# A change to a kernel

A Trainium2 kernel in raw Bass. Each change is traced through the code before it is run; then its result is given, and at the end why.

## The inputs

From the reference program:

~~~python
kernel_name = 'mk_recurrent_d1_jaxref_r8_e57d2d'
~~~

The reference program's inputs, by name, type and shape:

~~~text
L0_attn_x: float32 [1, 1024, 256]
L0_attn_Wq: float32 [256, 256]
L0_attn_Wk: float32 [256, 256]
L0_attn_Wv: float32 [256, 256]
L0_attn_Wo: float32 [256, 256]
L0_attn_lambda_q1: float32 [16]
L0_attn_lambda_k1: float32 [16]
L0_attn_lambda_q2: float32 [16]
L0_attn_lambda_k2: float32 [16]
L0_attn_g: float32 [32]
L0_ffn_gate_w: float32 [16, 256]
L0_ffn_expert_bias: float32 [16]
L0_ffn_w1: float32 [16, 256, 176]
L0_ffn_w2: float32 [16, 176, 256]
L0_ffn_w3: float32 [16, 256, 176]
L0_ffn_sw1: float32 [256, 352]
L0_ffn_sw2: float32 [352, 256]
L0_ffn_sw3: float32 [256, 352]
~~~

## The kernel

This version passes the check below. Parts that the changes do not touch are left out, as marked.

~~~python
import math
from contextlib import ExitStack
import concourse.bass as bass
from concourse import mybir
F32 = mybir.dt.float32
F32R = mybir.dt.float32r
BF16 = mybir.dt.bfloat16
ALU = mybir.AluOpType
ACT = mybir.ActivationFunctionType
X = mybir.AxisListType.X
P = 128
BANK = 512
T = 1024
E = 256
NT = T // P
KH = E // P
HEADS = 8
D = 16
DV = 2 * D
HALVES = 2
TH = T // HALVES
HH = HEADS // HALVES
EXPERTS, GROUPS, TOPK, TOPG = 16, 4, 4, 2
PER_GROUP = EXPERTS // GROUPS
INTER = 176
SHARED = 2 * INTER
ROUTED = EXPERTS * INTER
Q = P // EXPERTS
RTILES = INTER // Q
SH_SIZES = [P, P, SHARED - 2 * P]
SHT = len(SH_SIZES)
UNITS = SHT + RTILES
LAMBDA_INIT = 0.8 - 0.6 * math.exp(-0.3 * 12)
EPS = 1e-5
BIG = 3.0e38
Q_PART = [0, 0, 1, 1, 0, 2]
K_PART = [0, 1, 0, 1, 2, 0]
STACK = len(Q_PART) * D
STACK_DMAS = 16 * 2 * len(Q_PART)
ORDER = [7, 0, 6, 1, 5, 2, 4, 3]
STEPS = HH * NT
GROUP_OF = [1 + (ORDER[s % NT] >= 4) for s in range(STEPS)]
FIRST_GROUP = [sum(GROUP_OF[:s]) for s in range(STEPS)]
GPH = sum(GROUP_OF)
PIECES = 6
CHUNKS = PIECES * (UNITS + 1)
PHASES = STEPS + 2
LEAD = 12
def chunks_after(gap):
    if gap < 0:
        return range(0, LEAD)
    n = 4 * PHASES
    return range(LEAD + gap * (CHUNKS - LEAD) // n, LEAD + (gap + 1) * (CHUNKS - LEAD) // n)
def size_of(k):
    return SH_SIZES[k] if k < SHT else P
B_ACC, B_UP, B_GATE, B_SCORE, B_TRANS, B_OUT = 0, 2, 3, 4, 6, 7
CREDIT = 2
def build(nc, x, wq, wk, wv, wo, lq1, lk1, lq2, lk2, g, gate_w, bias, w1, w2, w3, sw1, sw2, sw3, out):
    ctx = ExitStack()
    with ctx:
        def sb(name, shape, dt=F32):
            return ctx.enter_context(nc.sbuf_tensor(name, shape, dt))
        def sem(name):
            return ctx.enter_context(nc.semaphore(name))
        qk_parts = nc.dram_tensor("qk_parts", [2, 3, E, T], BF16, kind="Internal").ap()
        xn_hi = sb("xn_hi", [P, KH, T], F32R)
        xn_lo = sb("xn_lo", [P, KH, T], F32R)
        w13 = sb("w13", [P, 2 * KH, ROUTED + SHARED])
        w2r = sb("w2r", [P, UNITS, E])
        wraw = sb("wraw", [P, 4, KH, E])
        w_ring = sb("w_ring", [P, 2, 2, 2 * KH, P], F32R)
        w2_ring = sb("w2_ring", [P, 2, 2, E], F32R)
        v_all = sb("v_all", [P, NT, E])
        v_hi = sb("v_hi", [P, NT, P], F32R)
        v_lo = sb("v_lo", [P, NT, P], F32R)
        cwb = sb("cwb", [P, T])
        cw_half = sb("cw_half", [P, TH])
        qs = sb("qs", [P, 2, 2, T], BF16)
        ks = sb("ks", [P, 2, 2, T], BF16)
        probs = sb("probs", [P, 2, 2, T])
        at_hi = sb("at_hi", [P, 2, BANK], F32R)
        at_lo = sb("at_lo", [P, 2, BANK], F32R)
        hid = sb("hid", [P, TH])
        h_hi = sb("h_hi", [P, 2, TH], F32R)
        h_lo = sb("h_lo", [P, 2, TH], F32R)
        ot = sb("ot", [P, HALVES, T])
        gate = sb("gate", [P, NT, E])
        ident = sb("ident", [P, P])
        ident_bf = sb("ident_bf", [P, P], BF16)
        causal = sb("causal", [P, P], BF16)
        lower16 = sb("lower16", [P, EXPERTS, EXPERTS])
        negmax = sb("negmax", [P, 4, 2])
        coef = sb("coef", [P, 4, 2])
        sums = sb("sums", [P, 2, HALVES, STEPS])
        gcol = sb("gcol", [P, 2])
        gw_raw = sb("gw_raw", [EXPERTS, E])
        gwt = sb("gwt", [P, 2, KH, EXPERTS], F32R)
        bias_b = sb("bias_b", [P, EXPERTS])
        lams = sb("lams", [P, 4, D])
        lam_t = sb("lam_t", [P, 8])
        stats = sb("stats", [P, NT, 6])
        mv = sb("mv", [P, NT, 2])
        ln_t = sb("ln_t", [P, 4, NT])
        small = sb("small", [P, 8, NT * EXPERTS])
        ps = ctx.enter_context(nc.psum_tensor("ps", [P, 8 * BANK], F32))
        def bank(b, n=1, rows=P):
            return ps[0:rows, b * BANK:(b + n) * BANK]
        xt = probs[:, 0].rearrange("p c (i e) -> p (c i) e", e=E)
        rank_a = probs[:, 1, 0].bitcast(BF16)
        rank_b = probs[:, 1, 1].bitcast(BF16)
        cw_rep = probs[:, 0, 0].rearrange("p (i r) -> p i r", r=P)
        resid = cwb[:, :].rearrange("p (s n) -> p s n", n=BANK)
        lg_t = hid
        stage = [t[:, :, :].rearrange("p a b -> p (a b)").bitcast(BF16)[:, 0:3 * T].rearrange("p (a t) -> p a t", a=3)
                 for t in (ot, gate)]
        sel_g = small[:, 0, 0:NT * GROUPS].rearrange("p (i a) -> p i a", a=GROUPS)
        def table(n):
            return small[:, n].rearrange("p (i e) -> p i e", e=EXPERTS)
        s_x1, s_wqkv, s_gatew, s_vecs, s_sh, s_w13, s_w2, s_wo = map(
            sem, ["x_in", "wqkv_in", "gate_in", "vecs_in", "shared_in", "w13_in", "w2_in", "wo_in"])
        s_x = [s_x1, sem("x_in_2")]
        s_const = sem("const_made")
        s_link_v, s_link_p, s_link_a = sem("vector_link"), sem("pool_link"), sem("scalar_link")
        s_var, s_std, s_xn, s_xt, s_xhi, s_xlo = map(
            sem, ["var_ready", "std_ready", "xn_ready", "xn_transposed", "xn_hi_ready", "xn_lo_ready"])
# ... lines 126 to 134 left out
        s_w13hi, s_w13lo, s_w2hi, s_w2lo = map(sem, ["w13_hi_split", "w13_lo_split", "w2_hi_split", "w2_lo_split"])
        s_a, s_b, s_th, s_u, s_uc, s_h, s_hhi, s_hlo, s_down = map(
            sem, ["w1_product", "w3_product", "tanh_ready", "silu_ready", "weighted_ready", "hidden_ready",
                  "hidden_hi", "hidden_lo", "down_done"])
# ... lines 139 to 157 left out
        def three(pe_out, a_hi, a_lo, b_hi, b_lo, first, last, skip=False):
            nc.tensor.matmul(pe_out, a_hi, b_hi, start=first, stop=False, skip_group_check=skip)
            nc.tensor.matmul(pe_out, a_hi, b_lo, start=False, stop=False, skip_group_check=skip)
            return nc.tensor.matmul(pe_out, a_lo, b_hi, start=False, stop=last, skip_group_check=skip)
        def proj_w(slot, part, kh):
            return w_ring[:, slot, part].rearrange("p m n -> p (m n)")[:, kh * E:(kh + 1) * E]
        def raw_tile(k):
            if k < SHT:
                return w13[:, :, ROUTED + k * P:ROUTED + k * P + size_of(k)]
            return w13[:, :, 0:ROUTED].rearrange("p m (e h) -> p m e h", h=INTER)[:, :, :, (k - SHT) * Q:(k - SHT + 1) * Q]
        def ring_tile(k, part, dt=None):
            t = w_ring[:, k % 2, part, :, 0:size_of(k)]
            t = t if dt is None else t.bitcast(dt)
            return t if k < SHT else t.rearrange("p m (e q) -> p m e q", q=Q)
        def w2_index(k):
            return k
        block = ctx.enter_context(nc.Block())
        @block.sync
        def _(sp):
# ... lines 177 to 180 left out
            for n, w in enumerate((wq, wk, wv)):
                sp.dma_start(wraw[:, n], w.rearrange("(k p) e -> p k e", p=P)).then_inc(s_wqkv, 16)
            for n, v in enumerate((lq1, lk1, lq2, lk2)):
                sp.dma_start(lams[:, n], v.rearrange("(o d) -> o d", o=1).to_broadcast([P, D])).then_inc(s_vecs, 16)
            sp.dma_start(bias_b[:, :], bias.rearrange("(o d) -> o d", o=1).to_broadcast([P, EXPERTS])).then_inc(s_vecs, 16)
            for n in range(HH):
                sp.dma_start(gcol[n * DV:(n + 1) * DV, 0:1], g.rearrange("(d o) -> d o", o=1)).then_inc(s_vecs, 16)
# ... lines 188 to 195 left out
            for e in range(EXPERTS):
                sp.dma_start(w2r[e * Q:(e + 1) * Q, SHT:, :], w2[e].rearrange("(j q) d -> q j d", q=Q)).then_inc(s_w2, 16)
            sp.dma_start(wraw[:, 3], wo.rearrange("(k p) e -> p k e", p=P)).then_inc(s_wo, 16)
            for n in range(4):
                sp.wait_ge(s_parts, 2 * n + 2)
# ... lines 201 to 205 left out
            with sp.Fori(0, HALVES) as hf:
                for a in range(HH):
                    sp.wait_ge(s_score, hf * (2 * STEPS) + (2 * NT * (a - 1) + CREDIT + 2 * NT))
                    for n in range(2):
                        stack = (qs, ks)[n]
                        for r, part in enumerate((Q_PART, K_PART)[n]):
                            row = ((n * 3 + part) * HALVES) * HH + a
                            sp.dma_start(stack[r * D:(r + 1) * D, a % 2],
                                         rows[bass.ds(hf * HH + row, 1)].rearrange("o d c t -> (o d) c t")).then_inc(s_stack[a % 2], 16)
            sp.wait_ge(s_fps, 1)
            sp.dma_start(x_again, xv).then_inc(s_xre, 16)
# ... lines 217 to 221 left out
        def _(pe):
# ... lines 223 to 289 left out
            with pe.Fori(0, HALVES) as hf:
                u0 = hf * UNITS
                n0 = hf * STEPS
                def piece(q):
                    k, r = divmod(q, PIECES)
                    if r < 2:
                        if k == UNITS:
                            return
                        m = size_of(k)
                        if r == 0:
                            pe.wait_ge(s_w13hi, u0 + (k + 1 + CREDIT))
                            pe.wait_ge(s_w13lo, u0 + (k + 1 + CREDIT))
                            pe.wait_ge(s_u, u0 + (k + CREDIT))
                        else:
                            pe.wait_ge(s_h, u0 + (k + CREDIT))
                        for kh in range(KH):
                            last = three(bank(B_UP + r, rows=m), w_ring[:, k % 2, 0, r * KH + kh, 0:m],
                                         w_ring[:, k % 2, 1, r * KH + kh, 0:m], xn_hi[:, kh, bass.ds(hf * TH, TH)],
                                         xn_lo[:, kh, bass.ds(hf * TH, TH)], kh == 0, kh == KH - 1)
                        last.then_inc((s_a, s_b)[r], 1)
                        return
                    k, i, m = k - 1, r - 2, size_of(k - 1)
                    if k < 0:
                        return
                    if i == 0:
                        pe.wait_ge(s_hhi, u0 + (k + 1 + CREDIT))
                        pe.wait_ge(s_hlo, u0 + (k + 1 + CREDIT))
                        pe.wait_ge(s_w2hi, u0 + (k + 1 + CREDIT))
                        pe.wait_ge(s_w2lo, u0 + (k + 1 + CREDIT))
                        if k == 0:
                            pe.wait_ge(s_accfree, hf + 1)
                    at = B_ACC * BANK + i * E
                    last = three(ps[:, at:at + E], h_hi[0:m, k % 2, i * P:(i + 1) * P], h_lo[0:m, k % 2, i * P:(i + 1) * P],
                                 w2_ring[0:m, k % 2, 0], w2_ring[0:m, k % 2, 1], k == 0 and i % 2 == 0, k == UNITS - 1, skip=True)
                    if i == 3:
                        last.then_inc(s_down, 1)
                def scores(s, c):
                    a, i = s // NT, ORDER[s % NT]
                    if c == 0 and s % NT == 0:
                        pe.wait_ge(s_stack[a % 2], hf * (HH // 2 * STACK_DMAS) + STACK_DMAS * (a // 2 + 1))
                    behind = 1 if (i < 4 and c == 1) else 0
                    pe.wait_ge(s_prob, n0 * 2 + (2 * s + c - behind + CREDIT))
                    w = (i + 1) * P
                    q = qs[0:STACK, a % 2, c, i * P:(i + 1) * P]
                    at = (B_SCORE + (c if i < 4 else 0)) * BANK
                    for lo in range(0, w, BANK):
                        hi = min(lo + BANK, w)
                        diagonal = hi == w
                        nc.tensor.matmul(ps[:, at + lo:at + hi], q, ks[0:STACK, a % 2, c, lo:hi], start=True, stop=not diagonal)
                        if diagonal:
                            last = nc.tensor.matmul(ps[:, at + w - P:at + w], ident_bf[:, :], causal[:, :], start=False, stop=True)
                    last.then_inc(s_score, 1)
                def transposes(s, grp):
                    if not 0 <= s < STEPS or grp >= GROUP_OF[s]:
                        return
                    i = ORDER[s % NT]
                    gi = FIRST_GROUP[s] + grp
                    if grp == 0:
                        pe.wait_ge(s_comb, n0 + (s + 1 + CREDIT))
                    pe.wait_ge(s_atlo, hf * GPH + (gi + CREDIT))
                    for j in range(4 * grp, min(4 * grp + 4, i + 1)):
                        last = nc.tensor.transpose(ps[:, B_TRANS * BANK + (j % 4) * P:B_TRANS * BANK + (j % 4 + 1) * P],
                                                   probs[:, s % 2, 0, j * P:(j + 1) * P], ident[:, :])
                    last.then_inc(s_trans, 1)
                def values(s, grp):
                    if not 0 <= s < STEPS or grp >= GROUP_OF[s]:
                        return
                    a, i = s // NT, ORDER[s % NT]
                    gi = FIRST_GROUP[s] + grp
                    if s == 0 and grp == 0:
                        pe.wait_ge(s_vhi, hf + 1)
                        pe.wait_ge(s_vlo, hf + 1)
                    if grp == 0:
                        pe.wait_ge(s_oev, n0 + (s + CREDIT))
                    pe.wait_ge(s_athi, hf * GPH + (gi + 1 + CREDIT))
                    pe.wait_ge(s_atlo, hf * GPH + (gi + 1 + CREDIT))
                    for j in range(4 * grp, min(4 * grp + 4, i + 1)):
                        last = three(ps[0:DV, B_OUT * BANK:B_OUT * BANK + P], v_hi[:, j, a * DV:(a + 1) * DV], v_lo[:, j, a * DV:(a + 1) * DV],
                                     at_hi[:, gi % 2, (j % 4) * P:(j % 4 + 1) * P], at_lo[:, gi % 2, (j % 4) * P:(j % 4 + 1) * P],
                                     j == 0, j == i)
                    last.then_inc(s_pv, 1)
                for gap in range(-1, 4 * PHASES):
                    p, sub = divmod(gap, 4)
                    if gap >= 0 and sub == 0:
                        if p < STEPS:
                            scores(p, 0)
                        values(p - 2, GROUP_OF[p - 2] - 1 if 0 <= p - 2 < STEPS and GROUP_OF[p - 2] == 2 else 9)
                    if gap >= 0 and sub == 1:
                        transposes(p - 1, 0)
                    if gap >= 0 and sub == 2 and p < STEPS:
                        scores(p, 1)
                    if gap >= 0 and sub == 3:
                        transposes(p - 1, 1)
                        values(p - 1, 0)
                    for q in chunks_after(gap):
                        piece(q)
            pe.wait_ge(s_sq, 1)
            for hf in range(HALVES):
                for i in range(NT):
                    at = (4 + hf) * BANK + i * HH
                    last = nc.tensor.matmul(ps[:, at:at + HH], squares[:, hf, i * P:(i + 1) * P], head_ones, start=True, stop=True)
            last.then_inc(s_ss, 1)
            pe.wait_ge(s_frep, 1)
            pe.wait_ge(s_accfree, 3)
            for hf in range(HALVES):
                for i in range(NT):
# ... lines 396 to 411 left out
        def _(act):
            for s in (s_w13hi, s_w2hi, s_th, s_hhi, s_prob, s_athi, s_oev):
                act.sem_inc(s, CREDIT)
            def split_hi(n):
                slot = (0, 1, 0, 1)[n]
                return nc.scalar.activation(w_ring[:, slot, 0].rearrange("p m n -> p (m n)"),
                                            wraw[:, n].rearrange("p k e -> p (k e)"), ACT.Copy)
            act.wait_ge(s_gwt_ps, 1)
            nc.scalar.activation(gwt[:, 0].rearrange("p k e -> p (k e)"), ps[:, 3 * BANK:3 * BANK + KH * EXPERTS], ACT.Copy).then_inc(s_gwt_hi, 1)
            act.wait_ge(s_wqkv, 48)
            split_hi(0).then_inc(s_phi, 1)
# ... lines 423 to 427 left out
            for c in range(2):
                act.wait_ge(s_xt, 4 * c + 4)
                for kh in range(KH):
                    nc.scalar.activation(xn_hi[:, kh, c * TH:(c + 1) * TH], bank(4 + 2 * c + kh), ACT.Copy).then_inc(s_xhi, 1)
            for r in range(8):
                n, c = r // 4, r % 2
# ... lines 434 to 436 left out
                nc.scalar.activation(stage[(r // 2) % 2][:, 0, c * TH:(c + 1) * TH], bank(r % 4), ACT.Copy,
                                     scale=D ** -0.5 if n == 0 else 1.0).then_inc(s_part0, 1)
                if r == 3:
                    act.wait_ge(s_plo, 1)
                    split_hi(2).then_inc(s_phi, 1)
            for c in range(2):
                act.wait_ge(s_lgt, c + 1)
                nc.scalar.activation(lg_t[32 * c:32 * c + EXPERTS, :], bank(4 + c, rows=EXPERTS), ACT.Copy).then_inc(s_lgc, 1)
            act.wait_ge(s_lg, 1)
            nc.scalar.activation(small[:, 1].rearrange("p (b n) -> p b n", b=2), bank(6, 2).rearrange("p (b n) -> p b n", b=2)[:, :, 0:4 * EXPERTS],
                                 ACT.Exp, scale=-1.0).then_inc(s_el, 1)
            for r in range(4):
                act.wait_ge(s_proj, 9 + r)
                nc.scalar.activation(v_all[:, 2 * r:2 * r + 2].rearrange("p i e -> p (i e)"), bank(r % 4), ACT.Copy).then_inc(s_v, 1)
            act.wait_ge(s_cwt, 1)
            nc.scalar.activation(cwb[:, :], bank(4, 2), ACT.Copy).then_inc(s_cwb, 1)
            act.wait_ge(s_v, 4)
            act.wait_ge(s_cwb, 1)
            with act.Fori(0, HALVES) as hf:
                u0 = hf * UNITS
                n0 = hf * STEPS
                def split_w13(k):
                    act.wait_ge(s_b, u0 + (k + 1))
                    nc.scalar.activation(ring_tile(k, 0), raw_tile(k), ACT.Copy).then_inc(s_w13hi, 1)
                def split_w2(k):
                    m = size_of(k)
                    act.wait_ge(s_down, u0 + (k + 1))
                    nc.scalar.activation(w2_ring[0:m, k % 2, 0], w2r[0:m, w2_index(k)], ACT.Copy).then_inc(s_w2hi, 1)
                def piece(q):
                    k, r = divmod(q, PIECES)
                    if k == UNITS:
                        return
                    m = size_of(k)
                    if r == 1:
                        act.wait_ge(s_a, u0 + (k + 1 + CREDIT))
                        act.wait_ge(s_hlo, u0 + (k + CREDIT))
                        nc.scalar.activation(hid[0:m], bank(B_UP, rows=m), ACT.Tanh, scale=0.5).then_inc(s_th, 1)
                    elif r == 3:
                        act.wait_ge(s_h, u0 + (k + 1 + CREDIT))
                        act.wait_ge(s_down, u0 + (k + 1))
                        nc.scalar.activation(h_hi[0:m, k % 2], hid[0:m], ACT.Copy).then_inc(s_hhi, 1)
                    elif r == 4 and k + 1 < UNITS:
                        split_w13(k + 1)
                    elif r == 5 and k + 1 < UNITS:
                        split_w2(k + 1)
                def exponentials(s, c):
                    i = ORDER[s % NT]
                    w = (i + 1) * P
                    at = (B_SCORE + (c if i < 4 else 0)) * BANK
                    act.wait_ge(s_negmax, n0 * 2 + (2 * s + c + 1))
                    if c == 0:
                        act.wait_ge(s_trans, hf * GPH + (FIRST_GROUP[s - 1] + 1 if s else 1 - 0))
                    nc.scalar.activation(probs[:, s % 2, c, 0:w], ps[:, at:at + w], ACT.Exp, bias=negmax[:, s % 4, c:c + 1],
                                         accum_out=sums[:, c, bass.ds(hf, 1), s]).then_inc(s_prob, 1)
                def copy_trans(s, grp):
                    if not 0 <= s < STEPS or grp >= GROUP_OF[s]:
                        return
                    gi = FIRST_GROUP[s] + grp
                    w = min(BANK, (ORDER[s % NT] + 1 - 4 * grp) * P)
                    act.wait_ge(s_trans, hf * GPH + (gi + 2))
                    act.wait_ge(s_pv, hf * GPH + (gi + 1))
                    nc.scalar.activation(at_hi[:, gi % 2, 0:w], ps[:, B_TRANS * BANK:B_TRANS * BANK + w], ACT.Copy).then_inc(s_athi, 1)
                def copy_out(s):
                    if not 0 <= s < STEPS:
                        return
                    a, i = s // NT, ORDER[s % NT]
                    act.wait_ge(s_pv, hf * GPH + (FIRST_GROUP[s] + GROUP_OF[s] + CREDIT))
                    nc.scalar.activation(ot[a * DV:(a + 1) * DV, bass.ds(hf, 1), i * P:(i + 1) * P].rearrange("p o t -> p (o t)"),
                                         ps[0:DV, B_OUT * BANK:B_OUT * BANK + P], ACT.Copy).then_inc(s_oev, 1)
                act.wait_ge(s_pv, hf * GPH + CREDIT)
                nc.scalar.activation(v_hi[:, :, :], v_all[:, :, bass.ds(hf * P, P)], ACT.Copy).then_inc(s_vhi, 1)
                act.wait_ge(s_uc, hf * RTILES + 1)
                nc.scalar.activation(cw_half[:, :], cwb[:, bass.ds(hf * TH, TH)], ACT.Copy).then_inc(s_cwhalf, 1)
                act.wait_ge(s_sh, 64)
                split_w13(0)
                split_w2(0)
                for gap in range(-1, 4 * PHASES):
                    p, sub = divmod(gap, 4)
                    if gap >= 0 and sub == 0:
                        if p < STEPS:
                            exponentials(p, 0)
                        copy_trans(p - 2, 1)
                    if gap >= 0 and sub == 1:
                        copy_trans(p - 1, 0)
                        copy_out(p - 2)
                    if gap >= 0 and sub == 2 and p < STEPS:
                        exponentials(p, 1)
                    for q in chunks_after(gap):
                        if q == PIECES * (SHT - 1) + 4:
                            act.wait_ge(s_w13, 64)
                            act.wait_ge(s_w2, 256)
                        piece(q)
                act.wait_ge(s_down, u0 + (UNITS + CREDIT))
                act.wait_ge(s_trans, hf * GPH + (GPH + 1))
                nc.scalar.activation(probs[:, 0, 0], bank(B_ACC, 2), ACT.Tanh, scale=0.5).then_inc(s_accth, 1)
            act.wait_ge(s_oev, HALVES * STEPS + CREDIT)
            act.wait_ge(s_fac, 1)
            nc.scalar.activation(squares[:, :, :], ot[:, :, :], ACT.Square).then_inc(s_sq, 1)
            act.wait_ge(s_wo, 16)
            act.wait_ge(s_b, HALVES * UNITS + CREDIT)
            split_hi(3).then_inc(s_wohi, 1)
            act.wait_ge(s_fac, 2)
            nc.scalar.activation(fac[:, 2], fac[:, 1], ACT.Sqrt).then_inc(s_sdf, 1)
            for hf in range(HALVES):
                act.wait_ge(s_on, hf + 1)
                nc.scalar.activation(xn_hi[:, hf], normed[:, hf], ACT.Copy).then_inc(s_onhi, 1)
        @block.vector
        def _(dve):
            links = [0]
            def link(ins):
                links[0] += 1
                ins.then_inc(s_link_v, 1)
                dve.wait_ge(s_link_v, links[0])
            for s in (s_u, s_h, s_comb, s_atlo):
                dve.sem_inc(s, CREDIT)
            dve.sem_inc(s_accfree, 1)
# ... lines 553 to 559 left out
            link(last)
            nc.vector.tensor_scalar(ln_t[:, 0], mv[:, :, 1], EPS, None, ALU.add).then_inc(s_var, 1)
            dve.wait_ge(s_std, 1)
            link(nc.vector.reciprocal(ln_t[:, 1], ln_t[:, 1]))
# ... lines 564 to 567 left out
            for i in range(NT):
                nc.vector.tensor_scalar(xt[:, i], xt[:, i], mv[:, i, 0:1], ln_t[:, 1, i:i + 1], ALU.subtract, ALU.mult).then_inc(s_xn, 1)
            dve.wait_ge(s_vecs, 144)
            for n in range(2):
# ... lines 572 to 574 left out
            dve.wait_ge(s_edot, 1)
            nc.vector.scalar_tensor_tensor(lam_t[:, 4:5], lam_t[:, 3:4], -LAMBDA_INIT, lam_t[:, 2:3], ALU.add, ALU.subtract).then_inc(s_lam, 1)
            nc.vector.tensor_scalar(gcol[:, 1:2], gcol[:, 0:1], 1.0 - LAMBDA_INIT, None, ALU.mult).then_inc(s_lam, 1)
            dve.wait_ge(s_gwt_hi, 1)
            nc.vector.tensor_tensor(gwt[:, 1].rearrange("p k e -> p (k e)"), ps[:, 3 * BANK:3 * BANK + KH * EXPERTS],
                                    gwt[:, 0].bitcast(F32).rearrange("p k e -> p (k e)"), ALU.subtract).then_inc(s_gwt, 1)
            for r in range(4):
                c, kh = r // 2, r % 2
                dve.wait_ge(s_xhi, r + 1)
                nc.vector.tensor_tensor(xn_lo[:, kh, c * TH:(c + 1) * TH], bank(4 + r),
                                        xn_hi[:, kh, c * TH:(c + 1) * TH].bitcast(F32), ALU.subtract).then_inc(s_xlo, 1)
            for r in range(8):
                n, c = r // 4, r % 2
# ... lines 588 to 591 left out
                link(nc.vector.tensor_copy(st[:, 1, at], resid[:, r % 2]))
                nc.vector.tensor_tensor(st[:, 2, at], resid[:, r % 2], st[:, 1, at], ALU.subtract).then_inc(s_parts, 1)
            sig, sc, masked, sel = table(2), table(3), table(4), table(5)
            dve.wait_ge(s_el, 1)
# ... lines 596 to 600 left out
            dve.wait_ge(s_const, 2)
            def rank(out, values, n, tmp_a, tmp_b, tile0, tiles):
                shape = [P, tiles, n, n]
                mine = values[:, tile0:tile0 + tiles].rearrange("p i (e o) -> p i e o", o=1).to_broadcast(shape)
                theirs = values[:, tile0:tile0 + tiles].rearrange("p i (o e) -> p i o e", o=1).to_broadcast(shape)
                lower = lower16[:, 0:n, 0:n].rearrange("p (o e) f -> p o e f", o=1).to_broadcast(shape)
                a = tmp_a[:, 0:tiles * n * n].rearrange("p (i e f) -> p i e f", e=n, f=n)
                b = tmp_b[:, 0:tiles * n * n].rearrange("p (i e f) -> p i e f", e=n, f=n)
                link(nc.vector.tensor_tensor(a, theirs, mine, ALU.is_gt))
                link(nc.vector.tensor_tensor(b, theirs, mine, ALU.is_ge))
                link(nc.vector.tensor_tensor(b, b, lower, ALU.mult))
                link(nc.vector.tensor_tensor(a, a, b, ALU.max))
                link(nc.vector.tensor_reduce(out[:, tile0:tile0 + tiles], a, axis=X, op=ALU.add))
            rank(sel_g, gmax, GROUPS, rank_a, rank_b, 0, NT)
            link(nc.vector.tensor_scalar(small[:, 0, 0:NT * GROUPS], small[:, 0, 0:NT * GROUPS], float(TOPG), None, ALU.is_lt))
            link(nc.vector.tensor_scalar(small[:, 6, 0:NT * GROUPS], small[:, 0, 0:NT * GROUPS], 1.0, BIG, ALU.subtract, ALU.mult))
            def by_expert(t):
                return t.rearrange("p (i a o) -> p (i a) o", a=GROUPS, o=1).to_broadcast([P, NT * GROUPS, PER_GROUP])
            m3 = small[:, 4].rearrange("p (i e) -> p i e", e=PER_GROUP)
            link(nc.vector.tensor_tensor(m3, small[:, 3].rearrange("p (i e) -> p i e", e=PER_GROUP), by_expert(small[:, 0, 0:NT * GROUPS]), ALU.mult))
            link(nc.vector.tensor_tensor(m3, m3, by_expert(small[:, 6, 0:NT * GROUPS]), ALU.add))
            rank(sel, masked, EXPERTS, rank_a, rank_b, 0, NT)
            link(nc.vector.tensor_scalar(small[:, 5], small[:, 5], float(TOPK), None, ALU.is_lt))
            link(nc.vector.tensor_tensor(small[:, 5], small[:, 5], small[:, 2], ALU.mult))
            link(nc.vector.tensor_reduce(small[:, 7, 0:NT], sel, axis=X, op=ALU.add))
            link(nc.vector.reciprocal(small[:, 7, NT:2 * NT], small[:, 7, 0:NT]))
            link(nc.vector.tensor_scalar(small[:, 7, NT:2 * NT], small[:, 7, NT:2 * NT], 0.5, None, ALU.mult))
            link(nc.vector.tensor_tensor(sel, sel, small[:, 7, NT:2 * NT].rearrange("p (i o) -> p i o", o=1).to_broadcast([P, NT, EXPERTS]), ALU.mult))
            nc.vector.tensor_copy(cw_rep.rearrange("p i (e q) -> p (i e) q", q=Q),
                                  small[:, 5].rearrange("p (n o) -> p n o", o=1).to_broadcast([P, NT * EXPERTS, Q])).then_inc(s_cwrep, 1)
            dve.wait_ge(s_lam, 2)
            with dve.Fori(0, HALVES) as hf:
                u0 = hf * UNITS
                n0 = hf * STEPS
                def piece(q):
                    k, r = divmod(q, PIECES)
                    if k == UNITS:
                        return
                    m = size_of(k)
                    if r == 1:
                        dve.wait_ge(s_th, u0 + (k + 1 + CREDIT))
                        nc.vector.scalar_tensor_tensor(hid[0:m], hid[0:m], 1.0, bank(B_UP, rows=m), ALU.add, ALU.mult).then_inc(s_u, 1)
                    elif r == 2:
                        dve.wait_ge(s_b, u0 + (k + 1 + CREDIT))
                        if k < SHT:
                            dve.wait_ge(s_u, u0 + (k + 1 + CREDIT))
                            nc.vector.scalar_tensor_tensor(hid[0:m], hid[0:m], 0.5, bank(B_GATE, rows=m), ALU.mult, ALU.mult).then_inc(s_h, 1)
                        else:
                            dve.wait_ge(s_uc, hf * RTILES + (k - SHT + 2))
                            nc.vector.tensor_tensor(hid[0:m], hid[0:m], bank(B_GATE, rows=m), ALU.mult).then_inc(s_h, 1)
                def maxima(s, c):
                    i = ORDER[s % NT]
                    w = (i + 1) * P
                    at = (B_SCORE + (c if i < 4 else 0)) * BANK
                    dve.wait_ge(s_score, n0 * 2 + (2 * s + c + 1 + CREDIT + 2 * NT))
                    nc.vector.tensor_reduce(negmax[:, s % 4, c:c + 1], ps[:, at:at + w], axis=X, op=ALU.max, negate=True).then_inc(s_negmax, 1)
                def combine(s):
                    if not 0 <= s < STEPS:
                        return
                    w = (ORDER[s % NT] + 1) * P
                    r2, cf = coef[:, s % 4, 0:1], coef[:, s % 4, 1:2]
                    dve.wait_ge(s_prob, n0 * 2 + (2 * s + 2 + CREDIT))
                    nc.vector.reciprocal(r2, sums[:, 1, bass.ds(hf, 1), s]).then_inc(s_chain, 1)
                    dve.wait_ge(s_chain, n0 * 2 + (2 * s + 1))
                    nc.vector.tensor_scalar(cf, r2, sums[:, 0, bass.ds(hf, 1), s], lam_t[:, 4:5], ALU.mult, ALU.mult).then_inc(s_chain, 1)
                    dve.wait_ge(s_chain, n0 * 2 + (2 * s + 2))
                    nc.vector.scalar_tensor_tensor(probs[:, s % 2, 0, 0:w], probs[:, s % 2, 1, 0:w], cf, probs[:, s % 2, 0, 0:w],
                                                   ALU.mult, ALU.add).then_inc(s_comb, 1)
                def copy_trans(s, grp):
                    if not 0 <= s < STEPS or grp >= GROUP_OF[s]:
                        return
                    gi = FIRST_GROUP[s] + grp
                    w = min(BANK, (ORDER[s % NT] + 1 - 4 * grp) * P)
                    dve.wait_ge(s_athi, hf * GPH + (gi + 1 + CREDIT))
                    nc.vector.tensor_tensor(at_lo[:, gi % 2, 0:w], ps[:, B_TRANS * BANK:B_TRANS * BANK + w],
                                            at_hi[:, gi % 2, 0:w].bitcast(F32), ALU.subtract).then_inc(s_atlo, 1)
                dve.wait_ge(s_vhi, hf + 1)
                nc.vector.tensor_tensor(v_lo[:, :, :], v_all[:, :, bass.ds(hf * P, P)], v_hi[:, :, :].bitcast(F32), ALU.subtract).then_inc(s_vlo, 1)
                for gap in range(-1, 4 * PHASES):
                    p, sub = divmod(gap, 4)
                    if gap >= 0 and sub == 0:
                        combine(p - 1)
                        if p < STEPS:
                            maxima(p, 0)
                        copy_trans(p - 2, 1)
                    if gap >= 0 and sub == 1:
                        copy_trans(p - 1, 0)
                    if gap >= 0 and sub == 2 and p < STEPS:
                        maxima(p, 1)
                    for q in chunks_after(gap):
                        piece(q)
                dve.wait_ge(s_accth, hf + 1)
                nc.vector.scalar_tensor_tensor(gate[:, bass.ds(hf * 4, 4)].rearrange("p i e -> p (i e)"), probs[:, 0, 0], 1.0, bank(B_ACC, 2),
                                               ALU.add, ALU.mult).then_inc(s_accfree, 1)
            dve.wait_ge(s_w13lo, HALVES * UNITS + CREDIT)
            dve.wait_ge(s_w13hi, HALVES * UNITS + CREDIT)
            link(nc.vector.memset(head_ones, 0.0))
            for n in range(HH):
                last = nc.vector.memset(tail[n * DV:(n + 1) * DV, 10496 + n:10497 + n], 1.0 / DV)
            last.then_inc(s_fac, 1)
            l1 = sums[:, 0].rearrange("p f (h i) -> p f h i", i=NT)
            link(nc.vector.tensor_tensor(fac[:, 0], l1, l1, ALU.mult))
            dve.wait_ge(s_ss, 1)
            for hf in range(HALVES):
                for pos, i in enumerate(ORDER):
                    src = ps[:, (4 + hf) * BANK + i * HH:(4 + hf) * BANK + (i + 1) * HH]
                    last = nc.vector.scalar_tensor_tensor(fac[:, 1, hf, :, pos], fac[:, 0, hf, :, pos], EPS, src, ALU.mult, ALU.add)
            last.then_inc(s_fac, 1)
            dve.wait_ge(s_sdf, 1)
            link(nc.vector.reciprocal(fac[:, 2], fac[:, 2]))
            link(nc.vector.tensor_tensor(fac[:, 3], fac[:, 2], fac[:, 2], ALU.mult))
            link(nc.vector.tensor_tensor(fac[:, 3], fac[:, 3], fac[:, 1], ALU.mult))
            link(nc.vector.tensor_scalar(fac[:, 3], fac[:, 3], -0.5, 1.5, ALU.mult, ALU.add))
            link(nc.vector.tensor_tensor(fac[:, 2], fac[:, 2], fac[:, 3], ALU.mult))
            for pos, i in enumerate(ORDER):
                last = nc.vector.tensor_copy(frep[:, i], fac[:, 2, :, :, pos].rearrange("p f h -> p (f h)").rearrange("p (h o) -> p h o", o=1)
# ... lines 717 to 719 left out
            for hf in range(HALVES):
                nc.vector.scalar_tensor_tensor(normed[:, hf], ot[:, hf], gcol[:, 1:2], bank(2 * hf, 2), ALU.mult, ALU.mult).then_inc(s_on, 1)
            for hf in range(HALVES):
                dve.wait_ge(s_onhi, hf + 1)
                nc.vector.tensor_tensor(xn_lo[:, hf], normed[:, hf], xn_hi[:, hf].bitcast(F32), ALU.subtract).then_inc(s_onlo, 1)
            dve.wait_ge(s_xre, 16)
            for r in range(4):
# ... lines 727 to 729 left out
                for i in (2 * r, 2 * r + 1):
                    nc.vector.scalar_tensor_tensor(result[:, i], result[:, i], 0.5, x_again[:, i], ALU.mult, ALU.add).then_inc(s_res, 1)
        @block.gpsimd
        def _(pool):
            links = [0]
            def link(ins):
                links[0] += 1
                ins.then_inc(s_link_p, 1)
                pool.wait_ge(s_link_p, links[0])
            for s in (s_w13lo, s_w2lo, s_hlo):
                pool.sem_inc(s, CREDIT)
# ... lines 741 to 753 left out
            def split_lo(n):
                slot = (0, 1, 0, 1)[n]
                return pool.tensor_tensor(out=w_ring[:, slot, 1].rearrange("p m n -> p (m n)"), in0=wraw[:, n].rearrange("p k e -> p (k e)"),
                                          in1=w_ring[:, slot, 0].bitcast(F32).rearrange("p m n -> p (m n)"), op=ALU.subtract)
            for n in range(3):
                pool.wait_ge(s_phi, n + 1)
                if n == 2:
                    pool.wait_ge(s_proj, 4)
                split_lo(n).then_inc(s_plo, 1)
            pool.wait_ge(s_v, 4)
            pool.wait_ge(s_cwb, 1)
            with pool.Fori(0, HALVES) as hf:
                u0 = hf * UNITS
                def split_w13(k):
                    pool.wait_ge(s_w13hi, u0 + (k + 1 + CREDIT))
                    pool.tensor_tensor(out=ring_tile(k, 1), in0=raw_tile(k), in1=ring_tile(k, 0, F32), op=ALU.subtract).then_inc(s_w13lo, 1)
                def split_w2(k):
                    m = size_of(k)
                    pool.wait_ge(s_w2hi, u0 + (k + 1 + CREDIT))
                    pool.tensor_tensor(out=w2_ring[0:m, k % 2, 1], in0=w2r[0:m, w2_index(k)], in1=w2_ring[0:m, k % 2, 0].bitcast(F32),
                                       op=ALU.subtract).then_inc(s_w2lo, 1)
                def piece(q):
                    k, r = divmod(q, PIECES)
                    if k == UNITS:
                        return
                    m = size_of(k)
                    if r == 1 and k >= SHT:
                        if k == SHT:
                            pool.wait_ge(s_cwhalf, hf + 1)
                        pool.wait_ge(s_u, u0 + (k + 1 + CREDIT))
                        pool.tensor_tensor(out=hid[:, :], in0=hid[:, :], in1=cw_half[:, :], op=ALU.mult).then_inc(s_uc, 1)
                    elif r == 3:
                        pool.wait_ge(s_hhi, u0 + (k + 1 + CREDIT))
                        pool.tensor_tensor(out=h_lo[0:m, k % 2], in0=hid[0:m], in1=h_hi[0:m, k % 2].bitcast(F32), op=ALU.subtract).then_inc(s_hlo, 1)
                    elif r == 4 and k + 1 < UNITS:
                        split_w13(k + 1)
                    elif r == 5 and k + 1 < UNITS:
                        split_w2(k + 1)
                split_w13(0)
                split_w2(0)
                for q in range(CHUNKS):
                    piece(q)
            pool.wait_ge(s_wohi, 1)
            split_lo(3).then_inc(s_wolo, 1)
_INS = ["L0_attn_x", "L0_attn_Wq", "L0_attn_Wk", "L0_attn_Wv", "L0_attn_Wo", "L0_attn_lambda_q1", "L0_attn_lambda_k1",
        "L0_attn_lambda_q2", "L0_attn_lambda_k2", "L0_attn_g", "L0_ffn_gate_w", "L0_ffn_expert_bias", "L0_ffn_w1",
        "L0_ffn_w2", "L0_ffn_w3", "L0_ffn_sw1", "L0_ffn_sw2", "L0_ffn_sw3"]
def kernel(**inputs):
    import numpy as _np
    import concourse.bacc as _bacc
    from concourse.bass_utils import run_bass_kernel_spmd as _run
    nc = _bacc.Bacc("TRN2", target_bir_lowering=False, num_devices=1)
    arrays, args = {}, []
    for name in _INS:
        a = _np.ascontiguousarray(inputs[name])
        arrays[name] = a
        args.append(nc.dram_tensor(name, a.shape, mybir.dt.from_np(a.dtype), kind="ExternalInput").ap())
    out = nc.dram_tensor("out", (1, T, E), F32, kind="ExternalOutput").ap()
    build(nc, *args, out)
    r = _run(nc, [arrays], core_ids=[0])
    return r.results[0]["out"]
~~~

## The check

Each version is built for the chip and then run in the instruction-level simulator with its race detector on. The run must end, and the outputs must be finite and agree with the reference within bounds. A version can fail by a data race, a semaphore race, a deadlock, NaN or inf, wrong values, a read of memory that it has not written, or a refusal by the build. The simulator fills memory that was never written with NaN and refuses most reads of bytes that still belong to an earlier tile.

## Change 1, to the kernel above

~~~diff
--- before.py
+++ after.py
@@ -80,7 +80,7 @@
         probs = sb("probs", [P, 2, 2, T])
         at_hi = sb("at_hi", [P, 2, BANK], F32R)
         at_lo = sb("at_lo", [P, 2, BANK], F32R)
-        hid = sb("hid", [P, TH])
+        hid = sb("hid", [P, 2, TH])
         h_hi = sb("h_hi", [P, 2, TH], F32R)
         h_lo = sb("h_lo", [P, 2, TH], F32R)
         ot = sb("ot", [P, HALVES, T])
@@ -101,16 +101,16 @@
         stats = sb("stats", [P, NT, 6])
         mv = sb("mv", [P, NT, 2])
         ln_t = sb("ln_t", [P, 4, NT])
-        small = sb("small", [P, 8, NT * EXPERTS])
         ps = ctx.enter_context(nc.psum_tensor("ps", [P, 8 * BANK], F32))
         def bank(b, n=1, rows=P):
             return ps[0:rows, b * BANK:(b + n) * BANK]
+        small = wraw[:, 0:2].rearrange("p n k e -> p (n k e)").rearrange("p (n t) -> p n t", n=8)
         xt = probs[:, 0].rearrange("p c (i e) -> p (c i) e", e=E)
         rank_a = probs[:, 1, 0].bitcast(BF16)
         rank_b = probs[:, 1, 1].bitcast(BF16)
         cw_rep = probs[:, 0, 0].rearrange("p (i r) -> p i r", r=P)
         resid = cwb[:, :].rearrange("p (s n) -> p s n", n=BANK)
-        lg_t = hid
+        lg_t = hid[:, 0]
         stage = [t[:, :, :].rearrange("p a b -> p (a b)").bitcast(BF16)[:, 0:3 * T].rearrange("p (a t) -> p a t", a=3)
                  for t in (ot, gate)]
         sel_g = small[:, 0, 0:NT * GROUPS].rearrange("p (i a) -> p i a", a=GROUPS)
@@ -373,14 +373,15 @@
                     if gap >= 0 and sub == 0:
                         if p < STEPS:
                             scores(p, 0)
-                        values(p - 2, GROUP_OF[p - 2] - 1 if 0 <= p - 2 < STEPS and GROUP_OF[p - 2] == 2 else 9)
+                        values(p - 2, 0)
                     if gap >= 0 and sub == 1:
                         transposes(p - 1, 0)
-                    if gap >= 0 and sub == 2 and p < STEPS:
-                        scores(p, 1)
+                    if gap >= 0 and sub == 2:
+                        if p < STEPS:
+                            scores(p, 1)
+                        values(p - 2, 1)
                     if gap >= 0 and sub == 3:
                         transposes(p - 1, 1)
-                        values(p - 1, 0)
                     for q in chunks_after(gap):
                         piece(q)
             pe.wait_ge(s_sq, 1)
@@ -462,23 +463,28 @@
                     m = size_of(k)
                     act.wait_ge(s_down, u0 + (k + 1))
                     nc.scalar.activation(w2_ring[0:m, k % 2, 0], w2r[0:m, w2_index(k)], ACT.Copy).then_inc(s_w2hi, 1)
+                def high_hidden(k):
+                    if k < 0:
+                        return
+                    m = size_of(k)
+                    act.wait_ge(s_h, u0 + (k + 1 + CREDIT))
+                    act.wait_ge(s_down, u0 + (k + 1))
+                    nc.scalar.activation(h_hi[0:m, k % 2], hid[0:m, k % 2], ACT.Copy).then_inc(s_hhi, 1)
                 def piece(q):
                     k, r = divmod(q, PIECES)
+                    if r == 0:
+                        high_hidden(k - 1)
                     if k == UNITS:
                         return
                     m = size_of(k)
                     if r == 1:
                         act.wait_ge(s_a, u0 + (k + 1 + CREDIT))
-                        act.wait_ge(s_hlo, u0 + (k + CREDIT))
-                        nc.scalar.activation(hid[0:m], bank(B_UP, rows=m), ACT.Tanh, scale=0.5).then_inc(s_th, 1)
+                        act.wait_ge(s_hlo, u0 + (k - 1 + CREDIT))
+                        nc.scalar.activation(hid[0:m, k % 2], bank(B_UP, rows=m), ACT.Tanh, scale=0.5).then_inc(s_th, 1)
                     elif r == 3:
-                        act.wait_ge(s_h, u0 + (k + 1 + CREDIT))
-                        act.wait_ge(s_down, u0 + (k + 1))
-                        nc.scalar.activation(h_hi[0:m, k % 2], hid[0:m], ACT.Copy).then_inc(s_hhi, 1)
-                    elif r == 4 and k + 1 < UNITS:
-                        split_w13(k + 1)
-                    elif r == 5 and k + 1 < UNITS:
-                        split_w2(k + 1)
+                        split_w2(k)
+                    elif r == 4 and k + 2 < UNITS:
+                        split_w13(k + 2)
                 def exponentials(s, c):
                     i = ORDER[s % NT]
                     w = (i + 1) * P
@@ -509,20 +515,21 @@
                 nc.scalar.activation(cw_half[:, :], cwb[:, bass.ds(hf * TH, TH)], ACT.Copy).then_inc(s_cwhalf, 1)
                 act.wait_ge(s_sh, 64)
                 split_w13(0)
-                split_w2(0)
+                split_w13(1)
                 for gap in range(-1, 4 * PHASES):
                     p, sub = divmod(gap, 4)
                     if gap >= 0 and sub == 0:
+                        copy_trans(p - 2, 1)
                         if p < STEPS:
                             exponentials(p, 0)
-                        copy_trans(p - 2, 1)
-                    if gap >= 0 and sub == 1:
+                    if gap >= 0 and sub == 2:
                         copy_trans(p - 1, 0)
+                        if p < STEPS:
+                            exponentials(p, 1)
+                    if gap >= 0 and sub == 3:
                         copy_out(p - 2)
-                    if gap >= 0 and sub == 2 and p < STEPS:
-                        exponentials(p, 1)
                     for q in chunks_after(gap):
-                        if q == PIECES * (SHT - 1) + 4:
+                        if q == PIECES * (SHT - 2) + 4:
                             act.wait_ge(s_w13, 64)
                             act.wait_ge(s_w2, 256)
                         piece(q)
@@ -637,17 +644,17 @@
                     if k == UNITS:
                         return
                     m = size_of(k)
-                    if r == 1:
+                    if r == 2:
                         dve.wait_ge(s_th, u0 + (k + 1 + CREDIT))
-                        nc.vector.scalar_tensor_tensor(hid[0:m], hid[0:m], 1.0, bank(B_UP, rows=m), ALU.add, ALU.mult).then_inc(s_u, 1)
-                    elif r == 2:
+                        nc.vector.scalar_tensor_tensor(hid[0:m, k % 2], hid[0:m, k % 2], 1.0, bank(B_UP, rows=m), ALU.add, ALU.mult).then_inc(s_u, 1)
+                    elif r == 5:
                         dve.wait_ge(s_b, u0 + (k + 1 + CREDIT))
                         if k < SHT:
                             dve.wait_ge(s_u, u0 + (k + 1 + CREDIT))
-                            nc.vector.scalar_tensor_tensor(hid[0:m], hid[0:m], 0.5, bank(B_GATE, rows=m), ALU.mult, ALU.mult).then_inc(s_h, 1)
+                            nc.vector.scalar_tensor_tensor(hid[0:m, k % 2], hid[0:m, k % 2], 0.5, bank(B_GATE, rows=m), ALU.mult, ALU.mult).then_inc(s_h, 1)
                         else:
                             dve.wait_ge(s_uc, hf * RTILES + (k - SHT + 2))
-                            nc.vector.tensor_tensor(hid[0:m], hid[0:m], bank(B_GATE, rows=m), ALU.mult).then_inc(s_h, 1)
+                            nc.vector.tensor_tensor(hid[0:m, k % 2], hid[0:m, k % 2], bank(B_GATE, rows=m), ALU.mult).then_inc(s_h, 1)
                 def maxima(s, c):
                     i = ORDER[s % NT]
                     w = (i + 1) * P
@@ -680,13 +687,13 @@
                     p, sub = divmod(gap, 4)
                     if gap >= 0 and sub == 0:
                         combine(p - 1)
+                        copy_trans(p - 2, 1)
                         if p < STEPS:
                             maxima(p, 0)
-                        copy_trans(p - 2, 1)
-                    if gap >= 0 and sub == 1:
+                    if gap >= 0 and sub == 2:
                         copy_trans(p - 1, 0)
-                    if gap >= 0 and sub == 2 and p < STEPS:
-                        maxima(p, 1)
+                        if p < STEPS:
+                            maxima(p, 1)
                     for q in chunks_after(gap):
                         piece(q)
                 dve.wait_ge(s_accth, hf + 1)
@@ -774,23 +781,24 @@
                                        op=ALU.subtract).then_inc(s_w2lo, 1)
                 def piece(q):
                     k, r = divmod(q, PIECES)
+                    if r == 0 and k > 0:
+                        m = size_of(k - 1)
+                        pool.wait_ge(s_hhi, u0 + (k + CREDIT))
+                        pool.tensor_tensor(out=h_lo[0:m, (k - 1) % 2], in0=hid[0:m, (k - 1) % 2], in1=h_hi[0:m, (k - 1) % 2].bitcast(F32),
+                                           op=ALU.subtract).then_inc(s_hlo, 1)
                     if k == UNITS:
                         return
-                    m = size_of(k)
-                    if r == 1 and k >= SHT:
+                    if r == 2 and k >= SHT:
                         if k == SHT:
                             pool.wait_ge(s_cwhalf, hf + 1)
                         pool.wait_ge(s_u, u0 + (k + 1 + CREDIT))
-                        pool.tensor_tensor(out=hid[:, :], in0=hid[:, :], in1=cw_half[:, :], op=ALU.mult).then_inc(s_uc, 1)
+                        pool.tensor_tensor(out=hid[:, k % 2], in0=hid[:, k % 2], in1=cw_half[:, :], op=ALU.mult).then_inc(s_uc, 1)
                     elif r == 3:
-                        pool.wait_ge(s_hhi, u0 + (k + 1 + CREDIT))
-                        pool.tensor_tensor(out=h_lo[0:m, k % 2], in0=hid[0:m], in1=h_hi[0:m, k % 2].bitcast(F32), op=ALU.subtract).then_inc(s_hlo, 1)
-                    elif r == 4 and k + 1 < UNITS:
-                        split_w13(k + 1)
-                    elif r == 5 and k + 1 < UNITS:
-                        split_w2(k + 1)
+                        split_w2(k)
+                    elif r == 4 and k + 2 < UNITS:
+                        split_w13(k + 2)
                 split_w13(0)
-                split_w2(0)
+                split_w13(1)
                 for q in range(CHUNKS):
                     piece(q)
             pool.wait_ge(s_wohi, 1)
~~~

### Trace

1. The diff, hunk by hunk.
- `hid` becomes [P, 2, TH].
- `small` becomes a view of `wraw[:, 0:2]`; `lg_t` becomes `hid[:, 0]`.
- PE: `values(p-2,0)` at sub 0 and `values(p-2,1)` at sub 2 (bank 7, `s_pv`).
- Scalar pieces: `high_hidden(k-1)` at r=0, a looser `s_hlo` wait, `split_w2(k)` at r=3, `split_w13(k+2)` at r=4.
- Scalar loop: prologue `split_w13(0)`, `split_w13(1)`; `copy_trans`, `exponentials` and `copy_out` reordered; the load wait moves to q=10.
- Vector: u at r=2, h at r=5; `copy_trans` reordered.
- Pool: h_lo(k-1) at r=0, uc at r=2, splits as on Scalar.

2. Space and shape. `hid` grows by 2 KiB per partition and `small` gives back 4 KiB, so the total falls. `wraw[:, 0:2]` holds 2·2·256 = 1024 floats, which is 8·128. Tables 0..3 lie over wq and 4..7 over wk. `hid[0:m, k % 2]` is [m,512], which matches `bank(B_UP, rows=m)`.

3. Can a write to `small` meet a live wq or wk? Readers are `split_hi(0)`, `split_hi(1)`, `split_lo(0)` and `split_lo(1)`. The first printed write is the Exp into `small[:, 1]`, behind `act.wait_ge(s_lg, 1)` and, earlier on Scalar, the eight r trips that consume the q and k projections. Those products use both parts of both ring slots, so both low splits precede them. PE's waits for them are left out, as are the Scalar wait lines of the r loop; right products rest on them. Vector writes the other tables after `s_el`. Vector lines 553 to 559 and 572 to 574, which run earlier, are left out; the printed lines show no earlier user. wv is `wraw[:, 2]` and wo is `wraw[:, 3]`, so neither overlaps.

4. Constants: NT=8, Q=8, RTILES=22, UNITS=25, CHUNKS=156, STEPS=32, PHASES=34, GPH=4·12=48.

5. Is `hid` reused too early? tanh(k) waits `s_hlo >= u0 + k - 1 + 2`. With credit 2, half 0 gives: k=0 needs 1; k=2 needs 3, so h_lo(0) is done; k=10 needs 11, so h_lo(0..8) are done. That is the previous user of the same slot. At half 1, k=0 needs 26, which covers only units 0..23, yet unit 24 also used slot 0. Does h_lo(24) race with this tanh? Scalar ended half 0 with `act.wait_ge(s_down, u0 + (UNITS + CREDIT))`, and PE's down(24) waits `s_hlo >= 27`. So h_lo(24) is finished. k=1 needs 27. Closed.

6. Is `w_ring` overwritten early? `split_w13(k)` waits `s_b >= u0+k+1`. The credit for `s_b` is in left-out lines, but the tail waits `HALVES * UNITS + CREDIT`, so it is 2. Then `split_w13(2)`, at unit 0, needs 3: b(0) done, and w1 of unit 0 precedes it (the TensorE page of the Trainium skill says matmuls complete in program order). Half 1, `split_w13(0)`: 26 covers units 0..23, while slot 0 was unit 24's; the same end-of-half `s_down` wait orders all of unit 24. In half 0 slots 0 and 1 last held projection weights; `act.wait_ge(s_v, 4)` before the loop follows the last projection copies. Counts: 0, 1, then 2..24 from k=0..22, making 25. Pool issues the same sequence, each behind `s_w13hi`.

7. w2 ring. `split_w2(k)` runs for k=0..24, waiting `s_down >= u0+k+1`, so down(k-2) is done. PE's down(k), in chunk unit k+1, waits `s_w2hi` and `s_w2lo` at `k+1+CREDIT`. Is the load wait early enough? q = 6·1+4 = 10 is unit 1, r=4, which issues `split_w13(3)`, the first routed tile; `split_w2(3)` comes later. Units 0..2 are covered by `s_sh` 64.

8. Hidden chain. `high_hidden(k)` waits h(k), and `s_down >= u0+k+1` frees `h_hi[k%2]` from k-2. Pool's h_lo(k-1) waits `s_hhi >= u0+k+2`, which is h_hi(k-1). At chunk unit 25, r=0, both engines handle unit 24 before returning. h(k) on Vector waits `s_u` for k<3 and `s_uc` afterwards, so its own u and Pool's product have landed. B_UP is released by `s_u`, B_GATE by `s_h`.

9. Can the FFN orders lock? Place each op at (unit, r). up(k) r0 needs w13(k), issued at (k-2, 4), and u(k-1) at (k-1, 2). gate(k) r1 needs h(k-1) at (k-1, 5). h_hi then h_lo of k-1 at (k, 0). tanh r1 needs up(k) r0 and h_lo(k-2) at (k-1, 0). u r2, uc r2. down(k-1) r2 needs h_hi and h_lo at r0 and w2(k-1) at (k-1, 3). `split_w13(k+2)` r4 needs gate(k) r1. h(k) r5 needs gate(k) and uc. Every dependency points earlier or to a same-slot producer without a return edge. In the prologue, `split_w13(1)` in half 0 needs `s_b` 2, which the credit supplies.

10. Attention order at phase p. Sub 0: scores(p,0) needs exp(p-1,1), from p-1 sub 2. Scalar does copy_trans(p-2,1), needing transposes(p-2,1) from p-1 sub 3; Vector follows with its copy_trans, then maxima(p,0), then Scalar's exp(p,0), which is after Scalar's copy. No cycle. Sub 1: transposes(p-1,0) needs combine(p-1) and the previous group's at_lo, both sub 0. Sub 2: copy_trans(p-1,0), then maxima(p,1) and exp(p,1). Sub 3: transposes(p-1,1) needs at_lo(p-1,0) from sub 2.

11. Are the `at_hi` slots free? Scalar waits `s_pv >= hf*48+gi+1`, meaning values through gi-2 with credit 2. For copy_trans(p-1,0) at sub 2, with two groups in p-2, gi-2 is (p-2,0), which PE issues at p sub 0. With one group, gi-2 is the last of p-3, issued at p-1. For copy_trans(p-2,1), gi-2 is also the last of p-3. Example: s=0 has groups 0 and 1, s=1 has group 2; copy_trans(1,0) at p=2 sub 2 needs values group 0, issued p=2 sub 0. Last: values(31,0) at p=33 sub 0; copy_out(31) at p=33 sub 3. GPH is even, so slot parity carries across halves.

12. Bank 7 and `probs`. values(s,0) waits `s_oev >= n0+s+2`, meaning copy_out(s-1), issued at phase s+1 sub 3, before phase s+2. Both groups of one s run before the next s starts. exp(s,0) waits transposes through s-2, which follow combine(s-2), so `probs[:, s%2]` is free.

13. Operand legality: Pool touches only SBUF (`hid`, `h_hi`, `h_lo`, `cw_half` and the rings among them), as the PSUM page of the Trainium skill requires.

14. Weighing: no printed line yields a fault. The riskiest new access is tanh of unit 0 in half 1 writing `hid[:, 0]`, closed by `act.wait_ge(s_down, u0 + (UNITS + CREDIT))`. What remains is `small` over `wraw`, resting partly on left-out lines. The forecast is a pass.

Verdict before the run: it passes the check (chance of passing: 82 in 100).

### Result

The version passed the check.

## Why change 1 passed

A near version was refused by the build:

~~~text
AssertionError: ran out of SBUF while allocating tensor small (dt.float32[128, 8, 128]); need 4096B, have 2848B (base=226496, top=229344)
  line 820, in kernel: build(nc, *args, out)
  line 104, in build: small = sb("small", [P, 8, NT * EXPERTS])
  line 62, in sb: return ctx.enter_context(nc.sbuf_tensor(name, shape, dt))
~~~

From that version to this one:

~~~diff
--- before.py
+++ after.py
@@ -102,8 +102,8 @@
         mv = sb("mv", [P, NT, 2])
         ln_t = sb("ln_t", [P, 4, NT])
-        small = sb("small", [P, 8, NT * EXPERTS])
         ps = ctx.enter_context(nc.psum_tensor("ps", [P, 8 * BANK], F32))
         def bank(b, n=1, rows=P):
             return ps[0:rows, b * BANK:(b + n) * BANK]
+        small = wraw[:, 0:2].rearrange("p n k e -> p (n k e)").rearrange("p (n t) -> p n t", n=8)
         xt = probs[:, 0].rearrange("p c (i e) -> p (c i) e", e=E)
         rank_a = probs[:, 1, 0].bitcast(BF16)
~~~

The place most easily broken was space. `hid = sb("hid", [P, 2, TH])` costs 2048 B more per partition. The near version kept the separate `small` tensor and was refused: "need 4096B, have 2848B" (229344 − 226496 = 2848). Without the growth of `hid`, 4896 B would have been free there, so `small` fitted with 800 B to spare. That is what protected the original.

The line that keeps this version legal is `small = wraw[:, 0:2].rearrange(...)`, which allocates nothing: 2·2·256 = 1024 floats = 8·128. The deciding rule, that an allocation must fit below the builder's top, comes from the message. That top, 229344 B, lies near the SBUF page's 224 KiB; the message governs this build.

Sharing the bytes brings an ordering risk: the wq and wk splits must have read them before `small` is written. On Scalar, `act.wait_ge(s_lg, 1)` and the eight projection copies precede the Exp into `small[:, 1]`; Vector's rank writes follow `dve.wait_ge(s_el, 1)`. Some PE waits are left out, so the pass supports this for the simulator only; no chip result is shown (not run).

The trace in hindsight. The forecast was right. Step 2 decided it: 2 KiB more for `hid`, 4 KiB back from `small`, which the near version's refusal confirms.

Step 10 is false in one detail: "the previous group's at_lo, both sub 0". When step p-2 has one group, that `at_lo` comes from `copy_trans(p-2, 0)` at phase p-1, sub 2. It is earlier still, so the order holds.

Step 9 checks the FFN order apart from attention, though they share queues; the pass settles that no deadlock arose in the simulator. Step 3 rests on left-out PE, Scalar and Vector lines; the pass settles that doubt for the simulator's race detector, not for a chip.

To carry over. When one buffer is doubled and another becomes a view of an older tensor, check both that the saved bytes cover the growth and that every reader of the old contents is ordered before the first write through the view.
